# A change to a kernel

A Trainium2 kernel in Tile for eight cores. Each change is traced through the code before it is run; then its result is given, and at the end why.

## The inputs

From the reference program:

~~~python
kernel_name = 'mk_xattn_ffn_d1_seqx_r4_da2e3f'
~~~

The reference program's inputs, by name, type and shape, before any split over the cores:

~~~text
x: bfloat16 [4, 512, 256]
ctx_1024: bfloat16 [4, 512, 256]
L0_xattn_Wq: bfloat16 [256, 256]
L0_xattn_bq: bfloat16 [256]
L0_xattn_Wk: bfloat16 [256, 256]
L0_xattn_bk: bfloat16 [256]
L0_xattn_Wv: bfloat16 [256, 256]
L0_xattn_bv: bfloat16 [256]
L0_xattn_Wg: bfloat16 [256, 256]
L0_xattn_bg: bfloat16 [256]
L0_xattn_Wo: bfloat16 [256, 256]
L0_xattn_bo: bfloat16 [256]
L0_ffn_gate_w: bfloat16 [256, 8]
L0_ffn_base_wgu: bfloat16 [256, 1408]
L0_ffn_base_wd: bfloat16 [704, 256]
L0_ffn_exp_wgu: bfloat16 [8, 256, 1408]
L0_ffn_exp_wd: bfloat16 [8, 704, 256]
~~~

## The kernel

This version passes the check below.

~~~python
import numpy as np
import ml_dtypes
import concourse.bass as bass
import concourse.tile as tile
from concourse import mybir
from concourse.libnrt import (
    PhysicalAddress,
    get_dma_mask_from_physical,
    logical_to_physical_core_id,
)
F32 = mybir.dt.float32
BF = mybir.dt.bfloat16
U32 = mybir.dt.uint32
I32 = mybir.dt.int32
ACTF = mybir.ActivationFunctionType
ALU = mybir.AluOpType
AX = mybir.AxisListType
P = 128
E = 256
HD = 16
I = 704
NE = 8
NJ = 6
C = 128
FLAG_AT = 4
NM = 11
def input_shard_spec():
    return {
        "x": (("core_a", "core_b"), "hbm", None),
        "ctx_1024": (("core_a", "core_b"), None, None),
    }
def _consts():
    c = np.zeros((P, 4 * P), np.float32)
    c[:, 0:P] = np.eye(P)
    c[:, P:2 * P] = np.triu(np.ones((P, P)), 1)
    c[:, 2 * P:3 * P] = 1.0
    c[:, 3 * P:4 * P] = np.arange(1, P + 1)[None, :]
    return c.astype(ml_dtypes.bfloat16)
def kernel(tc: tile.TileContext, ins: dict, outs: list) -> None:
    nc = tc.nc
    out = outs[0]
    x_in = ins["x"]
    ctx_in = ins["ctx_1024"]
    Wq, Wk, Wv = ins["L0_xattn_Wq"], ins["L0_xattn_Wk"], ins["L0_xattn_Wv"]
    Wg, Wo = ins["L0_xattn_Wg"], ins["L0_xattn_Wo"]
    bq, bk, bv = ins["L0_xattn_bq"], ins["L0_xattn_bk"], ins["L0_xattn_bv"]
    bg, bo = ins["L0_xattn_bg"], ins["L0_xattn_bo"]
    gate_w = ins["L0_ffn_gate_w"]
    bwgu, bwd = ins["L0_ffn_base_wgu"], ins["L0_ffn_base_wd"]
    ewgu, ewd = ins["L0_ffn_exp_wgu"], ins["L0_ffn_exp_wd"]
    cdram = nc.inline_tensor(_consts(), name="kconsts")
    ET = mybir.EngineType
    with tc.sbuf_pool(name="keep", bufs=1) as keep, tc.sbuf_pool(name="work", bufs=2) as work, \
            tc.psum_pool(name="ps", bufs=1) as ps, \
            tc.manual_schedule(engines={ET.PE, ET.Activation, ET.DVE, ET.Pool, ET.SP}):
        def bank(b, shape, dt, name):
            return ps.tile(shape, dt, name=name, offset=2048 * b)
        kept = {}
        def kt(shape, dt, name):
            if name not in kept:
                kept[name] = keep.tile(shape, dt, name=name)
            return kept[name]
        cst = keep.tile([P, 4 * P], BF, name="cst")
        ident = cst[:, 0:P]
        utri = cst[:, P:2 * P]
        ones = cst[:, 2 * P:3 * P]
        iota1 = cst[:, 3 * P:4 * P]
        one1 = cst[0:1, 2 * P:2 * P + 1]
        xs = keep.tile([P, 2, E], BF, name="xs")
        cown = keep.tile([P, 2, E], BF, name="cown")
        coth = keep.tile([P, E], BF, name="coth")
        wq = keep.tile([P, 2, E], BF, name="wq")
        wk = keep.tile([P, 2, E], BF, name="wk")
        wqp = keep.tile([P, 2, 2 * E], BF, name="wqp")
        wkp = keep.tile([P, 2, 2 * E], BF, name="wkp")
        wv = keep.tile([P, 2, E], BF, name="wv")
        wg = keep.tile([P, 2, E], BF, name="wg")
        wo = keep.tile([P, 2, E + 16], BF, name="wo")
        brow = keep.tile([1, 1, E], BF, name="brow")
        bgrow = keep.tile([1, 3 * P], BF, name="bgrow")
        borow = keep.tile([1, E + 16], BF, name="borow")
        bpad = keep.tile([8, P], BF, name="bpad")
        bcol = keep.tile([P, 8], F32, name="bcol")
        gw = keep.tile([P, 2, NE], BF, name="gw")
        vv = keep.tile([P, 4, 8, HD + 1], BF, name="vv")
        warm = keep.tile([P, 512], BF, name="warm")
        mhalf = keep.tile([P, 2], F32, name="mhalf")
        dum = keep.tile([P, 2], F32, name="dum")
        pid = nc.sync.partition_id()
        half = pid % 2
        xv = x_in.rearrange("b (p t) f -> p (b t) f", t=2)
        cv = ctx_in.rearrange("b (h p t) f -> h p (b t) f", h=2, t=2)
        def w_view(w):
            return w.rearrange("(k p) f -> p k f", p=P)
        nc.scalar.dma_start(out=xs[:], in_=xv)
        nc.scalar.dma_start(out=cst[:], in_=cdram[:, :])
        nc.scalar.dma_start(out=wk[:], in_=w_view(Wk))
        nc.sync.dma_start(out=cown[:], in_=cv[bass.ds(half, 1)].rearrange("h p t f -> p (h t) f"))
        nc.sync.dma_start(out=coth[:], in_=cv[bass.ds(1 - half, 1), :, 1, :].rearrange("h p f -> p (h f)"))
        nc.sync.dma_start(out=wq[:], in_=w_view(Wq))
        nc.sync.dma_start(out=wv[:], in_=w_view(Wv))
        nc.sync.dma_start(out=wg[:], in_=w_view(Wg))
        nc.sync.dma_start(out=wo[:, :, 0:E], in_=w_view(Wo))
        nc.sync.dma_start(out=gw[:], in_=w_view(gate_w))
        nc.vector.memset(bpad[:], 0.0)
        nc.vector.memset(bpad[0:4, :].rearrange("g (i d) -> g i d", d=32)[:, :, HD:HD + 2], 1.0)
        nc.vector.memset(warm[:], 0.0)
        nc.vector.memset(dum[:], 0.0)
        nc.vector.memset(mhalf[:], -0.5)
        nc.vector.memset(wkp[:], 0.0)
        nc.vector.memset(wqp[:], 0.0)
        nc.vector.memset(vv[:, :, :, HD:HD + 1], 2.0)
        for i, b in enumerate((bk, bq)):
            nc.gpsimd.dma_start(out=bpad[4 * i:4 * i + 4, :].rearrange("g (i d) -> g i d", d=32)[:, :, 0:HD], in_=b.rearrange("(g i d) -> g i d", g=4, d=HD))
        nc.gpsimd.dma_start(out=brow[0:1, 0, :], in_=bv.rearrange("(o f) -> o f", o=1))
        nc.gpsimd.dma_start(out=bgrow[0:1, P:], in_=bg.rearrange("(o f) -> o f", o=1))
        nc.gpsimd.dma_start(out=borow[0:1, 0:E], in_=bo.rearrange("(o f) -> o f", o=1))
        nc.scalar.activation(out=dum[:, 1:2], in_=dum[:, 0:1], func=ACTF.Exp)
        wdh = keep.tile([P, NE + 1, E], BF, name="wdh")
        wgu_t, wd_t = [], []
        for e in range(NE + 1):
            wt = keep.tile([P, 2, 2 * I], BF, name=f"wgu{e}")
            dt_ = keep.tile([P, 5, E], BF, name=f"wd{e}")
            srcg = bwgu if e == 0 else ewgu[e - 1]
            srcd = bwd if e == 0 else ewd[e - 1]
            nc.sync.dma_start(out=wt[:], in_=w_view(srcg))
            if e == 0:
                nc.sync.dma_start(out=wdh[64:128, 0, :], in_=bwd[0:64, :])
            nc.sync.dma_start(out=dt_[:], in_=srcd[64:704, :].rearrange("(j p) f -> p j f", p=P))
            if e == 0:
                nc.sync.dma_start(out=wdh[64:128, 1:, :], in_=ewd[:, 0:64, :].rearrange("e p f -> p e f"))
            wgu_t.append(wt)
            wd_t.append(dt_)
        xrT = keep.tile([P, 2, 2 * P], BF, name="xrT")
        xT = keep.tile([P, 2, 2 * P], BF, name="xT")
        cT = keep.tile([P, 2, 3 * P], BF, name="cT")
        qT = keep.tile([P, 4, 2 * P], BF, name="qT")
        kT = keep.tile([P, 4, 2 * P], BF, name="kT")
        xn = keep.tile([P, 2, E], BF, name="xn")
        gt = keep.tile([P, 3, P], F32, name="gt")
        x1 = [keep.tile([P, E], F32, name=f"x1_{t}") for t in range(2)]
        x2 = [keep.tile([P, E], BF, name=f"x2_{t}") for t in range(2)]
        x2T = [keep.tile([P, 2, P], BF, name=f"x2T_{t}") for t in range(2)]
        gx = keep.tile([P, 2, 16], BF, name="gx")
        def warmup(n, b=7):
            pw_ = bank(b, [P, 512], F32, "pwarm")
            for _ in range(n):
                nc.tensor.matmul(out=pw_[:], lhsT=warm[:, 0:P], rhs=warm[:], start=True, stop=True)
        warmup(5)
        def normalise(dst, src, mv, rs):
            nc.vector.tensor_scalar(
                out=dst, in0=src, scalar1=mv[:, 0:1], scalar2=rs[:, 0:1], op0=ALU.subtract, op1=ALU.mult)
        lna = []
        sta = keep.tile([P, 2, 6], F32, name="sta")
        mva = keep.tile([P, 2, 2], F32, name="mva")
        vea = keep.tile([P, 2], F32, name="vea")
        rsa = [keep.tile([P, 1], F32, name=f"rsa{t}") for t in range(2)]
        for t in range(2):
            nc.vector.bn_stats(out=sta[:, t, :], in_=xs[:, t, :])
        for t in range(2):
            nc.vector.bn_aggr(out=mva[:, t, :], in_=sta[:, t, :])
        for t in range(2):
            nc.vector.tensor_scalar(out=vea[:, t:t + 1], in0=mva[:, t, 1:2], scalar1=1e-5, scalar2=None, op0=ALU.add)
            nc.gpsimd.tensor_tensor(out=rsa[t][:], in0=vea[:, t:t + 1], in1=mhalf[:, 0:1], op=ALU.pow)
        nc.gpsimd.tensor_copy(out=bgrow[0:1, 0:P], in_=bgrow[0:1, P:2 * P])
        hbuf = [keep.tile([P, 6, P], BF, name=f"h{i}") for i in range(5)]
        nc.gpsimd.memset(wdh[0:64, :, :], 0.0)
        for hb in hbuf:
            nc.gpsimd.memset(hb[0:64, 0, :], 0.0)
        def pad_heads(dst, src):
            nc.vector.tensor_copy(out=dst.rearrange("p k (h d) -> p (k h) d", d=32)[:, :, 0:HD], in_=src.rearrange("p k (h d) -> p (k h) d", d=HD))
        pad_heads(wkp[:], wk[:])
        tpr = bank(6, [P, 2, 2, P], BF, "tpr")
        for k in range(2):
            for t in range(2):
                nc.tensor.transpose(out=tpr[:, k, t, :], in_=xs[:, t, k * P:(k + 1) * P], identity=ident)
        nc.scalar.copy(out=xrT[:].rearrange("p k f -> p (k f)"), in_=tpr[:].rearrange("p k t q -> p (k t q)"))
        tpbias = bank(3, [P, 8], BF, "tpbias")
        nc.tensor.transpose(out=tpbias[:], in_=bpad[:], identity=ident[0:8, 0:8])
        nc.vector.tensor_copy(out=bcol[:], in_=tpbias[:])
        tpc0 = bank(5, [P, 2, 2 * P], BF, "tpc0")
        for k in range(2):
            for t in range(2):
                nc.tensor.transpose(out=tpc0[:, k, t * P:(t + 1) * P], in_=cown[:, t, k * P:(k + 1) * P], identity=ident)
        nc.scalar.copy(out=cT[:, :, 0:2 * P], in_=tpc0[:])
        tpc1 = bank(4, [P, 2, P], BF, "tpc1")
        for k in range(2):
            nc.tensor.transpose(out=tpc1[:, k, :], in_=coth[:, k * P:(k + 1) * P], identity=ident)
        warmup(1)
        for t in range(2):
            normalise(xn[:, t, :], xs[:, t, :], mva[:, t, :], rsa[t])
            if t == 0:
                pad_heads(wqp[:], wq[:])
        tpx = bank(1, [P, 2, 2, P], BF, "tpx")
        for t in range(2):
            for k in range(2):
                nc.tensor.transpose(out=tpx[:, k, t, :], in_=xn[:, t, k * P:(k + 1) * P], identity=ident)
        nc.vector.tensor_copy(out=xT[:].rearrange("p k f -> p (k f)"), in_=tpx[:].rearrange("p k t q -> p (k t q)"))
        def k_proj(pk, gs):
            for n, g in enumerate(gs):
                c0 = 0 if g < 2 else P
                for k in range(2):
                    nc.tensor.matmul(out=pk[:, n, :], lhsT=wkp[:, k, g * P:(g + 1) * P], rhs=cT[:, k, c0:c0 + 2 * P], start=(k == 0), stop=(k == 1))
        def q_proj(pq, gs, t):
            for n, g in enumerate(gs):
                for k in range(2):
                    nc.tensor.matmul(out=pq[:, n, :], lhsT=wqp[:, k, g * P:(g + 1) * P], rhs=xT[:, k, t * P:(t + 1) * P], start=(k == 0), stop=(k == 1))
        pk0 = [bank(3 * g, [P, 1, 2 * P], F32, f"pk0_{g}") for g in range(2)]
        for g in range(2):
            k_proj(pk0[g], (g,))
        nc.scalar.activation(out=kT[:, 0, :], in_=pk0[0][:, 0, :], func=ACTF.Identity, bias=bcol[:, 0:1])
        nc.vector.tensor_scalar(out=kT[:, 1, :], in0=pk0[1][:, 0, :], scalar1=bcol[:, 1:2], scalar2=None, op0=ALU.add)
        nc.scalar.copy(out=cT[:, :, 2 * P:], in_=tpc1[:])
        pq0 = bank(2, [P, 2, P], F32, "pq0")
        q_proj(pq0, (0, 1), 0)
        nc.vector.tensor_tensor(out=qT[:, 0:2, 0:P], in0=pq0[:], in1=bcol[:, 4:6].unsqueeze(2).to_broadcast([P, 2, P]), op=ALU.add)
        pq1 = bank(6, [P, 4, P], F32, "pq1")
        q_proj(pq1, (0, 1, 2, 3), 1)
        nc.vector.tensor_tensor(out=qT[:, :, P:], in0=pq1[:], in1=bcol[:, 4:8].unsqueeze(2).to_broadcast([P, 4, P]), op=ALU.add)
        units = [(0, 0), (1, 0), (1, 1)]
        sst, pts, pos = {}, {}, {}
        def scores(u, c, nr=HD):
            qt, gg = units[u]
            ss = bank(2 * c, [P, 2, 2, 2, P], F32, "ss")
            pT = work.tile([P, 2, 2, 2, P], BF, name="pT", tag="pT", bufs=3)
            for kk in range(2):
                for hp in range(2):
                    for i in range(2):
                        r = 32 * (2 * c + i)
                        g = 2 * gg + hp
                        nc.tensor.matmul(
                            out=ss[:, i, hp, kk, :], lhsT=kT[r:r + nr, g, kk * P:(kk + 1) * P],
                            rhs=qT[r:r + nr, g, qt * P:(qt + 1) * P], start=True, stop=True, tile_position=(r, 0))
            nc.scalar.activation(out=pT[:], in_=ss[:], func=ACTF.Exp, scale=float(HD) ** -0.5)
            pts[u, c] = pT
        def pv(u, c):
            qt, gg = units[u]
            if c == 0:
                pos[u] = bank((5, 4, 5)[u], [P, 8, HD + 1], F32, "po")
            for i in range(2):
                for hp in range(2):
                    h = 4 * hp + 2 * c + i
                    for kk in range(2):
                        nc.tensor.matmul(
                            out=pos[u][:, h, :], lhsT=pts[u, c][:, i, hp, kk, :],
                            rhs=vv[:, 2 * gg + kk, h, :], start=(kk == 0), stop=(kk == 1))
        aT = [keep.tile([P, 2, P], BF, name=f"aT{u}") for u in range(3)]
        rec3 = keep.tile([P, 3, 8], F32, name="rec3")
        hl = [[keep.tile([P, P], BF, name=f"hl{u}_{s}") for s in range(2)] for u in range(3)]
        def gated_ops(u, late_eng):
            po = pos[u]
            rec = rec3[:, u, :].unsqueeze(2)
            on = work.tile([P, 8, HD], F32, name="on", tag="on")
            ag = work.tile([P, P], F32, name="ag", tag="ag")
            onf = on[:].rearrange("p h d -> p (h d)")
            def gate(eng, dst):
                if eng is nc.vector:
                    eng.scalar_tensor_tensor(out=dst[:], in0=gt[:, u, :], scalar=1.0, in1=onf, op0=ALU.add, op1=ALU.mult)
                else:
                    eng.tensor_tensor(out=dst[:], in0=gt1[u][:], in1=onf, op=ALU.mult)
            return [
                lambda: nc.vector.reciprocal(out=rec, in_=po[:, :, HD:HD + 1]),
                lambda: nc.vector.tensor_tensor(out=on[:], in0=po[:, :, 0:HD], in1=rec.to_broadcast([P, 8, HD]), op=ALU.mult),
                lambda: gate(nc.vector, hl[u][0]),
                lambda: (gate(late_eng, ag),
                         nc.gpsimd.tensor_tensor(out=hl[u][1][:], in0=ag[:], in1=hl[u][0][:], op=ALU.subtract)),
            ]
        def a_transposes(u, b, s, copy=nc.vector.tensor_copy):
            tp = bank(b, [P, P], BF, "tpa")
            nc.tensor.transpose(out=tp[:], in_=hl[u][s][:], identity=ident)
            copy(out=aT[u][:, s, :], in_=tp[:])
        def out_proj(t, b):
            px = bank(b, [P, E], F32, "px")
            us = [u for u in range(3) if units[u][0] == t]
            nc.tensor.matmul(out=px[:], lhsT=ones[0:1, :], rhs=borow[0:1, 0:E], start=True, stop=False)
            for u in us:
                nc.tensor.matmul(out=px[:], lhsT=aT[u][:, 0, :], rhs=wo[:, units[u][1], 0:E], start=False, stop=(u == us[-1]))
            return px
        def raw_logits(t, b):
            pl = bank(b, [P, 2 * NE], F32, "pl")
            us = [u for u in range(3) if units[u][0] == t]
            nc.tensor.matmul(out=pl[:], lhsT=ones[0:1, :], rhs=borow[0:1, E:], start=True, stop=False)
            for k in range(2):
                nc.tensor.matmul(out=pl[:], lhsT=xrT[:, k, t * P:(t + 1) * P], rhs=gx[:, k, :], start=False, stop=False)
            for s in range(2):
                for u in us:
                    nc.tensor.matmul(out=pl[:], lhsT=aT[u][:, s, :], rhs=wo[:, units[u][1], E:], start=False, stop=(s == 1 and u == us[-1]))
            return pl
        gxf = keep.tile([P, 2, NE], F32, name="gxf")
        m2f = keep.tile([P, 2, NE], F32, name="m2f")
        woT = keep.tile([P, 2, E], BF, name="woT")
        boc = keep.tile([P, 2], BF, name="boc")
        brf = keep.tile([1, NE], F32, name="brf")
        pms = keep.tile([P, 18], F32, name="pms")
        m2s = keep.tile([P, 3, 16], F32, name="m2s")
        def split(dst, src):
            nc.gpsimd.tensor_copy(out=dst[..., 0:NE], in_=src)
            nc.gpsimd.tensor_tensor(out=dst[..., NE:2 * NE], in0=src, in1=dst[..., 0:NE], op=ALU.subtract)
        def consts_a():
            pm = bank(7, [P, 18], F32, "pm")
            pwt = bank(4, [P, 2, E], BF, "pwt")
            for k in range(2):
                nc.tensor.matmul(out=pm[:, 0:NE], lhsT=ones, rhs=gw[:, k, :], start=(k == 0), stop=(k == 1))
            for k in range(2):
                nc.tensor.matmul(out=pm[:, 16 + k:17 + k], lhsT=borow[0:1, k * P:(k + 1) * P], rhs=one1, start=True, stop=True)
            nc.vector.tensor_copy(out=pms[:, 0:NE], in_=pm[:, 0:NE])
            nc.vector.tensor_copy(out=boc[:], in_=pm[:, 16:18])
            for kg in range(2):
                for kf in range(2):
                    nc.tensor.transpose(out=pwt[:, kg, kf * P:(kf + 1) * P], in_=wo[:, kf, kg * P:(kg + 1) * P], identity=ident)
            nc.vector.tensor_copy(out=woT[:], in_=pwt[:])
            nc.gpsimd.tensor_scalar(out=pms[:, 0:NE], in0=pms[:, 0:NE], scalar1=-1.0 / E, scalar2=None, op0=ALU.mult)
            nc.gpsimd.tensor_tensor(out=gxf[:], in0=gw[:], in1=pms[:, 0:NE].unsqueeze(1).to_broadcast([P, 2, NE]), op=ALU.add)
            split(gx[:], gxf[:])
        def consts_b():
            pm2 = bank(7, [P, 3, 16], F32, "pm2")
            for kf in range(2):
                for kg in range(2):
                    nc.tensor.matmul(out=pm2[:, kf, :], lhsT=woT[:, kg, kf * P:(kf + 1) * P], rhs=gx[:, kg, :], start=(kg == 0), stop=(kg == 1))
            for kg in range(2):
                nc.tensor.matmul(out=pm2[0:1, 2, :], lhsT=boc[:, kg:kg + 1], rhs=gx[:, kg, :], start=(kg == 0), stop=(kg == 1))
            nc.vector.tensor_copy(out=m2s[:, 0:2, :], in_=pm2[:, 0:2, :])
            nc.vector.tensor_copy(out=m2s[0:1, 2, :], in_=pm2[0:1, 2, :])
            nc.gpsimd.tensor_tensor(out=m2f[:], in0=m2s[:, 0:2, 0:NE], in1=m2s[:, 0:2, NE:], op=ALU.add)
            nc.gpsimd.tensor_tensor(out=brf[:], in0=m2s[0:1, 2, 0:NE], in1=m2s[0:1, 2, NE:], op=ALU.add)
            split(wo[:, :, E:], m2f[:])
            split(borow[0:1, E:], brf[:])
        iot8 = keep.tile([P, NE], F32, name="iot8")
        nc.gpsimd.tensor_scalar(out=iot8[:], in0=iota1[:, 0:NE], scalar1=-1.0, scalar2=None, op0=ALU.add)
        scores(0, 0)
        scores(0, 1)
        consts_a()
        pvv = bank(5, [P, 4, P], F32, "pvv")
        nc.tensor.matmul(out=pvv[:].rearrange("p (g t) f -> p g t f", g=2), lhsT=ones[0:1, :], rhs=brow[0:1, 0, :].rearrange("o (g f) -> o g f", g=2).unsqueeze(2).to_broadcast([1, 2, 2, P]), start=True, stop=False)
        for b in range(4):
            g, blk = b // 2, b // 2 + b % 2
            for k in range(2):
                nc.tensor.matmul(out=pvv[:, b, :], lhsT=cT[:, k, blk * P:(blk + 1) * P], rhs=wv[:, k, g * P:(g + 1) * P], start=False, stop=(b == 3 and k == 1))
        nc.vector.tensor_copy(out=vv[:, :, :, 0:HD], in_=pvv[:].rearrange("p b (h d) -> p b h d", d=HD))
        scores(1, 0)
        pk1 = bank(4, [P, 2, 2 * P], F32, "pk1")
        k_proj(pk1, (2, 3))
        nc.vector.tensor_tensor(out=kT[:, 2:4, :], in0=pk1[:], in1=bcol[:, 2:4].unsqueeze(2).to_broadcast([P, 2, 2 * P]), op=ALU.add)
        pv(0, 0)
        scores(1, 1)
        warmup(1, 6)
        consts_b()
        pg = bank(6, [P, 3, P], F32, "pg")
        nc.tensor.matmul(out=pg[:], lhsT=ones[0:1, :], rhs=bgrow[0:1, :], start=True, stop=False)
        for u, (t, f) in enumerate(units):
            for k in range(2):
                nc.tensor.matmul(out=pg[:, u, :], lhsT=xT[:, k, t * P:(t + 1) * P], rhs=wg[:, k, f * P:(f + 1) * P], start=False, stop=(u == 2 and k == 1))
        nc.scalar.activation(out=gt[:], in_=pg[:], func=ACTF.Tanh, scale=0.5)
        gt1 = [keep.tile([P, P], F32, name=f"gt1_{u}") for u in range(2)]
        for u in range(2):
            nc.gpsimd.tensor_scalar(out=gt1[u][:], in0=gt[:, u, :], scalar1=1.0, scalar2=None, op0=ALU.add)
        pv(0, 1)
        scores(2, 0)
        for op in gated_ops(0, nc.gpsimd):
            op()
        pv(1, 0)
        scores(2, 1)
        warmup(3)
        a_transposes(0, 6, 0)
        sel = [keep.tile([P, NE], BF, name=f"sel{t}") for t in range(2)]
        dif = [keep.tile([P, NE], F32, name=f"dif{t}") for t in range(2)]
        cw = [keep.tile([P, NE], BF, name=f"cw{t}") for t in range(2)]
        dl = [keep.tile([P, 1], F32, name=f"dl{t}") for t in range(2)]
        th = [keep.tile([P, 1], F32, name=f"th{t}") for t in range(2)]
        qpos = [keep.tile([P, NE], F32, name=f"qpos{t}") for t in range(2)]
        G = [keep.tile([P, NE, C], BF, name=f"G{t}") for t in range(2)]
        def route_ops(t, pl):
            lg = kt([P, NE], F32, f"lg{t}")
            lgs = kt([P, NE], F32, f"lgs{t}")
            m8 = kt([P, 8], F32, f"m8{t}")
            i8 = kt([P, 8], U32, f"i8{t}")
            i8f = kt([P, 2], F32, f"i8f{t}")
            oh = kt([P, 2, NE], BF, f"oh{t}")
            def one_hot(s):
                nc.vector.tensor_scalar(out=oh[:, s, :], in0=iot8[:], scalar1=i8f[:, s:s + 1], scalar2=None, op0=ALU.is_equal)
            return [
                lambda: nc.vector.tensor_copy(out=lg[:], in_=pl[:, NE:]),
                lambda: nc.vector.tensor_tensor(out=lgs[:], in0=pl[:, 0:NE], in1=lg[:], op=ALU.add),
                lambda: nc.vector.max(out=m8[:], in_=lgs[:]),
                lambda: nc.vector.max_index(out=i8[:], in_max=m8[:], in_values=lgs[:]),
                lambda: nc.vector.tensor_copy(out=i8f[:], in_=i8[:, 0:2]),
                lambda: (one_hot(0), one_hot(1)),
                lambda: (nc.vector.tensor_tensor(out=sel[t][:], in0=oh[:, 0, :], in1=oh[:, 1, :], op=ALU.add),
                         nc.gpsimd.tensor_tensor(out=dif[t][:], in0=oh[:, 0, :], in1=oh[:, 1, :], op=ALU.subtract),
                         nc.gpsimd.tensor_tensor(out=dl[t][:], in0=m8[:, 0:1], in1=m8[:, 1:2], op=ALU.subtract)),
            ]
        def ln_ops(t):
            st = kt([P, 6], F32, f"stb{t}")
            mv = kt([P, 2], F32, f"mvb{t}")
            ve = kt([P, 1], F32, f"veb{t}")
            rs = kt([P, 1], F32, f"rsb{t}")
            return mv, rs, [
                lambda: nc.vector.bn_stats(out=st[:], in_=x1[t][:]),
                lambda: nc.vector.bn_aggr(out=mv[:], in_=st[:]),
                lambda: (nc.vector.tensor_scalar(out=ve[:], in0=mv[:, 1:2], scalar1=1e-5, scalar2=None, op0=ALU.add),
                         nc.gpsimd.tensor_tensor(out=rs[:], in0=ve[:], in1=mhalf[:, 0:1], op=ALU.pow)),
            ]
        def interleave(*lists):
            for i in range(max(len(l) for l in lists)):
                for l in lists:
                    if i < len(l):
                        l[i]()
        def positions(t, b):
            pp = bank(b, [P, NE], F32, "pp")
            if t == 1:
                nc.tensor.matmul(out=pp[:], lhsT=ones, rhs=sel[0][:], start=True, stop=False)
            nc.tensor.matmul(out=pp[:], lhsT=utri, rhs=sel[t][:], start=(t == 0), stop=True)
            nc.vector.scalar_tensor_tensor(out=qpos[t][:], in0=pp[:], scalar=1.0, in1=sel[t][:], op0=ALU.add, op1=ALU.mult)
        def onehots(t, es):
            for e in es:
                nc.vector.tensor_scalar(out=G[t][:, e, :], in0=iota1, scalar1=qpos[t][:, e:e + 1], scalar2=None, op0=ALU.is_equal)
        def weights(t, rs):
            nc.gpsimd.tensor_tensor(out=dl[t][:], in0=dl[t][:], in1=rs[:], op=ALU.mult)
            nc.scalar.activation(out=th[t][:], in_=dl[t][:], func=ACTF.Tanh, scale=0.5)
            nc.vector.scalar_tensor_tensor(out=cw[t][:], in0=dif[t][:], scalar=th[t][:, 0:1], in1=sel[t][:], op0=ALU.mult, op1=ALU.add)
        def x2_transposes(t, b, copy=nc.vector.tensor_copy):
            tp = bank(b, [P, 2, P], BF, "tpb")
            for k in range(2):
                nc.tensor.transpose(out=tp[:, k, :], in_=x2[t][:, k * P:(k + 1) * P], identity=ident)
            copy(out=x2T[t][:], in_=tp[:])
        nh = [0]
        okc = keep.tile([P, 40], BF, name="okc")
        clamp = keep.tile([P, 3, 8], F32, name="clamp")
        low = keep.tile([1, 1], F32, name="low")
        flag = keep.tile([1, 1], I32, name="flag")
        def check_cols():
            nc.gpsimd.tensor_scalar(out=clamp[:], in0=rec3[:], scalar1=1e-30, scalar2=1e25, op0=ALU.max, op1=ALU.min)
            nc.gpsimd.tensor_tensor(out=clamp[:], in0=clamp[:], in1=rec3[:], op=ALU.subtract)
            nc.gpsimd.tensor_scalar(out=okc[:, 0:24].rearrange("p (u h) -> p u h", u=3), in0=clamp[:], scalar1=0.0, scalar2=None, op0=ALU.is_equal)
            for t in range(2):
                nc.gpsimd.tensor_scalar(out=okc[:, 24 + 8 * t:32 + 8 * t], in0=qpos[t][:], scalar1=C + 0.5, scalar2=None, op0=ALU.is_lt)
        def gate_up(w, rhs, b0, run=True, check=False):
            u = (w, rhs, [bank(b0 + i, [P, 4, P], F32, f"gu{i}") for i in range(3)])
            if not run:
                return u
            for i in range(3):
                gu_mm(u, i)
            if check:
                nc.tensor.matmul(out=u[2][2][0:1, 3, 0:40], lhsT=ones[:, 0:1], rhs=okc[:], start=True, stop=True)
            h = gu_act(u)
            swiglu_mult(h)
            if check:
                nc.vector.tensor_reduce(out=low[:], in_=u[2][2][0:1, 3, 0:40], axis=AX.X, op=ALU.min)
                nc.vector.tensor_scalar(out=flag[:], in0=low[:], scalar1=P - 0.5, scalar2=None, op0=ALU.is_lt)
            return h[2]
        def gu_mm(u, i):
            w, rhs, gu = u
            for m in range(4 * i, min(NM, 4 * i + 4)):
                for k in range(2):
                    nc.tensor.matmul(out=gu[i][:, m % 4, :], lhsT=wgu_t[w][:, k, m * P:(m + 1) * P], rhs=rhs(k), start=(k == 0), stop=(k == 1))
        def gu_act(u, h=None):
            gu = u[2]
            sl = work.tile([P, 6, P], BF, name="sl", tag="sl")
            if h is None:
                h = hbuf[nh[0] % 4]
                nh[0] += 1
            nc.scalar.activation(out=sl[64:128, 0:4, :], in_=gu[0][0:64, :, :], func=ACTF.Silu)
            nc.scalar.activation(out=sl[0:64, 1:5, :], in_=gu[0][64:128, :, :], func=ACTF.Silu)
            nc.scalar.activation(out=sl[64:128, 4:6, :], in_=gu[1][0:64, 0:2, :], func=ACTF.Silu)
            nc.scalar.activation(out=sl[0:64, 5:6, :], in_=gu[1][64:128, 0:1, :], func=ACTF.Silu)
            return gu, sl, h
        def swiglu_mult_pool(b):
            gu, sl, h = b
            u = keep.tile([P, 6, P], BF, name="ub")
            nc.scalar.copy(out=u[:, 1:3, :], in_=gu[1][:, 2:4, :])
            nc.scalar.copy(out=u[64:128, 0, :], in_=gu[1][64:128, 1, :])
            nc.scalar.copy(out=u[:, 3:6, :], in_=gu[2][:, 0:3, :])
            return [
                lambda: nc.gpsimd.tensor_tensor(out=h[64:128, 0, :], in0=u[64:128, 0, :], in1=sl[64:128, 0, :], op=ALU.mult),
                lambda: nc.gpsimd.tensor_tensor(out=h[:, 1:3, :], in0=u[:, 1:3, :], in1=sl[:, 1:3, :], op=ALU.mult),
                lambda: nc.gpsimd.tensor_tensor(out=h[:, 3:6, :], in0=u[:, 3:6, :], in1=sl[:, 3:6, :], op=ALU.mult),
            ]
        def swiglu_mult(b, eng=nc.vector):
            gu, sl, h = b
            eng.tensor_tensor(out=h[64:128, 0, :], in0=gu[1][64:128, 1, :], in1=sl[64:128, 0, :], op=ALU.mult)
            eng.tensor_tensor(out=h[:, 1:3, :], in0=gu[1][:, 2:4, :], in1=sl[:, 1:3, :], op=ALU.mult)
            eng.tensor_tensor(out=h[:, 3:6, :], in0=gu[2][:, 0:3, :], in1=sl[:, 3:6, :], op=ALU.mult)
        def down(w, h, out, start, stop):
            for j in range(6):
                rhs = wdh[:, w, :] if j == 0 else wd_t[w][:, j - 1, :]
                nc.tensor.matmul(out=out, lhsT=h[:, j, :], rhs=rhs, start=(start and j == 0), stop=(stop and j == 5))
        pv(1, 1)
        px = out_proj(0, 6)
        nc.vector.tensor_tensor(out=x1[0][:], in0=px[:], in1=xs[:, 0, :], op=ALU.add)
        pv(2, 0)
        warmup(1)
        a_transposes(0, 0, 1)
        pl = raw_logits(0, 1)
        pv(2, 1)
        warmup(2)
        mv20, rs20, ops = ln_ops(0)
        g1 = gated_ops(1, nc.gpsimd)
        interleave(ops[:2] + [ops[2]], g1[:2])
        route = route_ops(0, pl)
        g2 = gated_ops(2, nc.vector)
        interleave(g1[2:], route[:2], g2[:2])
        a_transposes(1, 4, 0)
        normalise(x2[0][:], x1[0][:], mv20, rs20)
        warmup(3)
        nc.scalar.activation(out=dum[:, 1:2], in_=dum[:, 0:1], func=ACTF.Silu)
        interleave(g2[2:], route[2:])
        a_transposes(2, 3, 0, nc.scalar.copy)
        x2_transposes(0, 6, nc.scalar.copy)
        a_transposes(1, 4, 1, nc.scalar.copy)
        px = out_proj(1, 5)
        nc.vector.tensor_tensor(out=x1[1][:], in0=px[:], in1=xs[:, 1, :], op=ALU.add)
        positions(0, 6)
        a_transposes(2, 4, 1, nc.scalar.copy)
        pl = raw_logits(1, 3)
        ub0 = gate_up(0, lambda k: x2T[0][:, k, :], 0, False)
        for i in range(3):
            gu_mm(ub0, i)
        mv21, rs21, ops = ln_ops(1)
        nmr = keep.tile([P, 1], F32, name="nmr")
        ops.append(lambda: (
            nc.gpsimd.tensor_scalar(out=nmr[:], in0=mv21[:, 0:1], scalar1=rs21[:, 0:1], scalar2=-1.0, op0=ALU.mult, op1=ALU.mult),
            nc.scalar.activation(out=x2[1][:], in_=x1[1][:], func=ACTF.Identity, scale=rs21[:, 0:1], bias=nmr[:, 0:1])))
        interleave(ops, route_ops(1, pl))
        hb0 = gu_act(ub0)
        onehots(0, range(0, 2))
        positions(1, 5)
        onehots(0, range(2, 4))
        onehots(1, range(0, 4))
        warmup(2)
        x2_transposes(1, 6, nc.scalar.copy)
        xg = [keep.tile([P, 2, 4, C], BF, name=f"xg{i}") for i in range(2)]
        GT = [keep.tile([P, 4, 2, P], BF, name=f"GT{i}") for i in range(2)]
        wsl = keep.tile([P, NE], F32, name="wsl")
        def gather(i, k, b):
            pgx = bank(b, [P, 4 * C], F32, "pgx")
            for t in range(2):
                nc.tensor.matmul(out=pgx[:], lhsT=x2[t][:, k * P:(k + 1) * P], rhs=G[t][:, 4 * i:4 * i + 4, :].rearrange("p e c -> p (e c)"), start=(t == 0), stop=(t == 1))
            dst = xg[i][:, k].rearrange("p e c -> p (e c)")
            if k == 0:
                nc.vector.tensor_copy(out=dst, in_=pgx[:])
            else:
                nc.scalar.copy(out=dst, in_=pgx[:])
        def slot_weights():
            pw = bank(6, [P, NE], F32, "pw")
            for e in range(NE):
                for t in range(2):
                    nc.tensor.matmul(out=pw[:, e:e + 1], lhsT=G[t][:, e, :], rhs=cw[t][:, e:e + 1], start=(t == 0), stop=(t == 1))
            nc.vector.tensor_scalar(out=wsl[:], in0=pw[:], scalar1=0.5, scalar2=None, op0=ALU.mult)
        def g_transposes(i, b, copy=nc.scalar.copy):
            tpg = bank(b, [P, 4, 2, P], BF, "tpg")
            for e in range(4):
                for t in range(2):
                    nc.tensor.transpose(out=tpg[:, e, t, :], in_=G[t][:, 4 * i + e, :], identity=ident)
            copy(out=GT[i][:], in_=tpg[:])
        def slots_down(e, h):
            py = bank(6, [P, E], F32, "py")
            down(e + 1, h, py[:], True, True)
            y = work.tile([P, E], BF, name="y", tag="y")
            nc.vector.tensor_scalar(out=y[:], in0=py[:], scalar1=wsl[:, e:e + 1], scalar2=None, op0=ALU.mult)
            return y
        def combine(e, y, acc, last=False):
            for t in range(2):
                nc.tensor.matmul(out=acc[:, t, :], lhsT=GT[e // 4][:, e % 4, t, :], rhs=y[:], start=False, stop=(last and t == 1))
        def expert(e, run=True, flag_at=None):
            return gate_up(e + 1, lambda k: xg[e // 4][:, k, e % 4, :], 0 if e > 0 and e % 2 == 0 else 3, run, e == flag_at)
        def run_all(ops):
            for op in ops:
                op()
        def row_max(u):
            qt, gg = units[u]
            for hp in range(2):
                g = 2 * gg + hp
                mx = kt([P, 4], F32, "mx")
                L = kt([P, 4, 32], BF, "L")
                nc.vector.memset(L[:], 0.0)
                for i in range(4):
                    r = 32 * i
                    s_ = bank(i, [P, 2 * P], F32, "srow")
                    nc.tensor.matmul(out=s_[:], lhsT=qT[r:r + HD, g, qt * P:(qt + 1) * P], rhs=kT[r:r + HD, g, :], start=True, stop=True, tile_position=(r, 0))
                    nc.vector.tensor_reduce(out=mx[:, i:i + 1], in_=s_[:], axis=AX.X, op=ALU.max)
                nc.vector.tensor_scalar(out=L[:, :, HD], in0=mx[:], scalar1=-1.0, scalar2=None, op0=ALU.mult)
                nc.vector.scalar_tensor_tensor(out=L[:, :, HD + 1], in0=mx[:], scalar=-1.0, in1=L[:, :, HD], op0=ALU.mult, op1=ALU.subtract)
                tl = bank(4, [P, P], BF, "tl")
                nc.tensor.transpose(out=tl[:], in_=L[:].rearrange("p i d -> p (i d)"), identity=ident)
                qs = qT[:, g, qt * P:(qt + 1) * P]
                nc.vector.tensor_tensor(out=qs, in0=qs, in1=tl[:], op=ALU.add)
        fin = keep.tile([P, 2, E], BF, name="fin")
        def finish(acc):
            for t in range(2):
                nc.vector.tensor_tensor(out=fin[:, t, :], in0=acc[:, t, :], in1=x1[t][:], op=ALU.add)
        def safe_forward():
            for u in range(3):
                row_max(u)
                for c in range(2):
                    scores(u, c, HD + 2)
                    pv(u, c)
                run_all(gated_ops(u, nc.vector))
                for s in range(2):
                    a_transposes(u, 6, s)
            for t in range(2):
                px = out_proj(t, 6)
                nc.vector.tensor_tensor(out=x1[t][:], in0=px[:], in1=xs[:, t, :], op=ALU.add)
                pl = raw_logits(t, 0)
                mv, rs, ops = ln_ops(t)
                run_all(ops + route_ops(t, pl))
                normalise(x2[t][:], x1[t][:], mv, rs)
                positions(t, 1)
                weights(t, rs)
                x2_transposes(t, 6)
            acc = bank(7, [P, 2, E], F32, "acc")
            for t in range(2):
                h = gate_up(0, lambda k: x2T[t][:, k, :], 0)
                down(0, h, acc[:, t, :], t == 0, False)
            for p in range(2):
                if p:
                    for t in range(2):
                        nc.vector.tensor_scalar(out=qpos[t][:], in0=qpos[t][:], scalar1=float(-C), scalar2=None, op0=ALU.add)
                for t in range(2):
                    onehots(t, range(NE))
                for i in range(2):
                    for k in range(2):
                        gather(i, k, 3 + k)
                    g_transposes(i, 6)
                slot_weights()
                for e in range(NE):
                    combine(e, slots_down(e, expert(e)), acc, p == 1 and e == NE - 1)
            finish(acc)
        hs, ys = {}, {}
        onehots(1, range(4, 8))
        gather(0, 0, 3)
        gather(0, 1, 4)
        hmul = swiglu_mult_pool(hb0)
        weights(0, rs20)
        weights(1, rs21)
        onehots(0, range(4, 8))
        g_transposes(0, 6)
        hs[0] = expert(0)
        for op in hmul:
            op()
        check_cols()
        ub1 = gate_up(0, lambda k: x2T[1][:, k, :], 0, False)
        for i in range(3):
            gu_mm(ub1, i)
        slot_weights()
        gather(1, 1, 7)
        gather(1, 0, 6)
        hb1 = gu_act(ub1, hbuf[4])
        ue1 = expert(1, False)
        for i in range(3):
            gu_mm(ue1, i)
        g_transposes(1, 7, nc.vector.tensor_copy)
        swiglu_mult(hb1)
        he1 = gu_act(ue1)
        swiglu_mult(he1)
        hs[1] = he1[2]
        ys[0] = slots_down(0, hs[0])
        acc = bank(7, [P, 2, E], F32, "acc")
        down(0, hb0[2], acc[:, 0, :], True, False)
        for e in range(2, NE):
            hs[e] = expert(e, flag_at=FLAG_AT)
            combine(e - 2, ys[e - 2], acc)
            ys[e - 1] = slots_down(e - 1, hs[e - 1])
        down(0, hb1[2], acc[:, 1, :], False, False)
        combine(NE - 2, ys[NE - 2], acc)
        ys[NE - 1] = slots_down(NE - 1, hs[NE - 1])
        combine(NE - 1, ys[NE - 1], acc, True)
        flag_v = nc.values_load(flag[0:1, 0:1], engines=[ET.PE, ET.Activation, ET.DVE, ET.Pool, ET.SP], min_val=0, max_val=1)
        finish(acc)
        with tc.If(flag_v > 0, preferred_fallthrough_block=False):
            safe_forward()
        every = keep.tile([P, 8, 2 * E], BF, name="every")
        ov = out.rearrange("b (h p t) f -> p (b h) (t f)", h=2, t=2)
        fin2 = fin[:].rearrange("p t f -> p (t f)")
        def core_of(logical, node):
            return logical_to_physical_core_id(logical, node, trn_type="TRN2")
        groups = ((1, 2, 4), (5, 6), (3, 7))
        group_of = {r: i for i, g in enumerate(groups) for r in g}
        with tc.collective(replica_groups=[list(range(8))], shared_outs=[every[:]], sems=len(groups)) as cc:
            for arm in tc.SwitchCoreId([ET.Pool, ET.SP, ET.Activation], n=256):
                node = arm.node_id_4 & 1
                rank = arm.logical % 8
                first = arm.logical - rank
                root = core_of(first, node)
                masks = [get_dma_mask_from_physical(core_of(first + r, node), root) for r in range(8)]
                if rank == 0:
                    nc.sync.dma_start(out=ov[:, 0], in_=fin2)
                    cc.wait_entry_barrier(synchronizes=[every[:]])
                    for i, g in enumerate(groups):
                        cc.wait_inc(cc.sems[i], sum(bin(masks[r]).count("1") for r in g), acquire=[every[:, r, :] for r in g])
                        r = 0
                        while r < len(g):
                            n = 2 if r + 1 < len(g) and g[r + 1] == g[r] + 1 else 1
                            eng = nc.scalar if r else nc.sync
                            eng.dma_start(out=ov[:, g[r]:g[r] + n], in_=every[:, g[r]:g[r] + n])
                            r += n
                else:
                    pa = PhysicalAddress.from_phys(root)
                    cc.remote_dma(
                        every[:, rank, :], fin2, remote_sem=cc.sems[group_of[rank]], pid=pa.pnc, routing_id=arm.pa.rid,
                        dma_engine_mask=masks[rank])
~~~

## The check

Each version is built for the chip and then run in the instruction-level simulator with its race detector on. The run must end, and the outputs must be finite and agree with the reference within bounds. A version can fail by a data race, a semaphore race, a deadlock, NaN or inf, wrong values, a read of memory that it has not written, or a refusal by the build. The simulator fills memory that was never written with NaN and refuses most reads of bytes that still belong to an earlier tile. Tile gives a tile its slot at its first write; tiles of one tag take their slots in the order in which the code first writes them, while other ready work may be reordered; a deadlock over slots is found when the kernel is built.

## Change 1, to the kernel above

~~~diff
--- before.py
+++ after.py
@@ -231,7 +231,7 @@
                         nc.tensor.matmul(
                             out=ss[:, i, hp, kk, :], lhsT=kT[r:r + nr, g, kk * P:(kk + 1) * P],
                             rhs=qT[r:r + nr, g, qt * P:(qt + 1) * P], start=True, stop=True, tile_position=(r, 0))
-            nc.scalar.activation(out=pT[:], in_=ss[:], func=ACTF.Exp, scale=float(HD) ** -0.5)
+            nc.scalar.activation(out=pT[:], in_=ss[:], func=ACTF.Exp, scale=float(HD) ** -0.5 * (1000 if nr == HD else 1))
             pts[u, c] = pT
         def pv(u, c):
             qt, gg = units[u]
@@ -605,6 +605,7 @@
                 run_all(ops + route_ops(t, pl))
                 normalise(x2[t][:], x1[t][:], mv, rs)
                 positions(t, 1)
+                nc.vector.scalar_tensor_tensor(out=qpos[t][:], in0=sel[t][:], scalar=96.0, in1=qpos[t][:], op0=ALU.mult, op1=ALU.add)
                 weights(t, rs)
                 x2_transposes(t, 6)
             acc = bank(7, [P, 2, E], F32, "acc")
~~~

### Trace

1. Hunk 1 alters the `scale` of the Exp in `scores`: with `nr == HD` it becomes 0.25 * 1000 = 250, and with `nr == HD + 2` it stays 0.25. It touches `ss` (banks 0-1, 2-3) and `pT` values only. Hunk 2 adds one DVE `scalar_tensor_tensor` in `safe_forward`, after `positions(t, 1)`: `qpos = sel * 96 + qpos`, shapes [P, 8], bf16 and fp32 in, fp32 out.

2. Fast calls: `scores(0..2, c)` use nr=16, so every fast unit gets scale 250. An exponent above about 88 gives inf. Does the kernel notice? `po` column 16 sums 2*exp, so `rec` becomes 0 for inf, or below 1e-30 for exponents past about 69. `clamp` is max 1e-30, min 1e25, minus `rec3`: for rec=0 this leaves 1e-30, and `is_equal 0.0` gives 0. A zero denominator gives rec=inf and a difference of -inf, also 0. NaN compares unequal. So `okc` stays 0/1.

3. The check matmul sums 128 rows of `okc` into `u[2][2][0:1, 3, 0:40]`, `low` takes the minimum, and `low < 127.5` sets `flag` to 1. One failing row among 128 x 24 denominators is enough. Exponents are 250 times raw dot products over 256 keys; input magnitudes are not printed, but a core with no overflow would need all dots below about 0.28. With flag 1, `tc.If(flag_v > 0)` runs `safe_forward`.

4. Could fast NaNs spoil `okc[24:40]`? `qpos` comes from `sel`, which comes from `is_equal` against `i8f`. NaN logits may give odd indices, yet one-hots remain 0/1, so `qpos` is finite. How `max_index` treats NaN rows is not printed.

5. Does NaN survive into the safe path? Untouched by attention: `kT`, `qT`, `vv`, `gt`, `gt1`, `wo`, `gx`, `cT`. Rewritten before reading: `rec3`, `hl`, `aT` per unit, `x1`, `x2`, `x2T`, `sel`, `dif`, `dl`, `th`, `cw`, then `G`, `xg`, `GT`, `wsl`, `y`, `fin`. In `hbuf`, `h[0:64, 0, :]` was zeroed by Pool and never overwritten; the rest is rewritten by `swiglu_mult`.

6. PSUM leftovers: each group opens with start=True. For `acc` in bank 7, `down(0, h, acc[:, 0, :], True, ...)` clears the bits of the whole bank; the t=1 half then meets clear bits and overwrites. The Trainium skill's PSUM page says a matmul without `first_mm` overwrites where the bit is clear, so stale NaN in the second half is dropped.

7. Safe scores: `row_max` puts -max in rows 32i+16 and its residual in 32i+17 of `qT`; `kT` carries ones there from `bpad[0:4]`, and `qT` rows start at 0 because `bpad[4:8]` and the `wqp` padding are zero. Units (0,0), (1,0), (1,1) hit distinct (g, qt), so nothing is added twice. nr=18, scale 0.25: softmax against its row maximum, finite.

8. Added op: DVE, all SBUF, starting at partition 0, elementwise in place. Its predecessor on DVE writes `qpos[t]`; the read-after-write is visible in the access patterns, so dependency tracking covers it. `sel[t]` is already written. `positions(1, 1)` reads `sel[0]`, not `qpos[0]`, so the shift cannot enter twice.

9. Does the shift preserve the answer? A selected token at position n holds n+96; an unselected one holds 0. Pass p=0 matches `iota1` 1..128, thus n=1..32. Then `qpos` loses 128: n=33..160 becomes 1..128, and unselected becomes -128, matching nothing. 512 selections over 8 experts average 64; trouble needs n above 160. First, middle, last: n=1 in slot 97 of p=0, n=64 in slot 32 of p=1, n=160 in slot 128. Empty slots carry zeros.

10. Second pass: `slot_weights` and `g_transposes` rerun on the new `G`, and `combine` adds into the same `acc`, with `last` only at p=1, e=7. Expert banks 0-2 or 3-5, gather 3-4, bank 6 and `acc` in 7 do not overlap.

11. `check_cols` reads the fast `qpos` earlier on Pool; the safe writes sit behind the flag derived from it. The remote send reads `fin`, rewritten by `finish(acc)` inside the If, each core deciding for itself.

12. Forecast: the edit should drive every core through the fallback and both slot passes, giving the same result. The riskiest part is non-finite intermediates in the discarded fast pass, where a simulator may object; the stated check asks finite outputs, and `finish(acc)` in `safe_forward` replaces them. A pass is expected.

Verdict before the run: it passes the check (chance of passing: 69 in 100).

### Result

The version produced NaN or inf.

~~~text
concourse.bass_interp.WorkerFailure: Worker process crashed during simulation: 1 (exit code 1), 2 (exit code 1), 3 (exit code 1), 4 (exit code 1), 5 (exit code 1), 6 (exit code 1), 7 (exit code 1), 8 (exit code 1)
Worker 1 raised bass_rust.NonfiniteError: dt.float32@ss_310_set:[[1024, 128], [1, 1024]]_acted has 56033 nonfinite elements, 42.749786376953125%
(The other workers' errors are in this exception's `raised`, and on stderr.)
~~~

## Trying a fix

The message names the activated fp32 value of an `ss` tile: 128 partitions by 1024 elements, 131072 in all, of which 56033 or 42.75% are nonfinite. The fast calls of `scores` have nr=16, so hunk 1 makes the scale 0.25 * 1000 = 250; any dot product above about 88.7 / 250 = 0.355 overflows Exp. Steps 2 and 12 foresaw the infinities, but the simulator stops at the Exp itself, before `clamp` or `flag` exists. Hunk 2 is not involved. A repair that keeps the trigger in `rec3` must push a fast denominator outside 1e-30..1e25 there while every value stays finite. Overflowing upward leaves only a narrow band of exponents, 69 to 88. A constant bias of -70 uses the other limit: 512 * exp(-70) is about 2e-28, whose reciprocal is about 5e27. The safe call keeps bias 0.

~~~diff
--- before.py
+++ after.py
@@ -108,4 +108,5 @@
         nc.vector.memset(dum[:], 0.0)
         nc.vector.memset(mhalf[:], -0.5)
+        nc.vector.memset(mhalf[:, 1:2], -70.0)
         nc.vector.memset(wkp[:], 0.0)
         nc.vector.memset(wqp[:], 0.0)
@@ -232,5 +233,5 @@
                             out=ss[:, i, hp, kk, :], lhsT=kT[r:r + nr, g, kk * P:(kk + 1) * P],
                             rhs=qT[r:r + nr, g, qt * P:(qt + 1) * P], start=True, stop=True, tile_position=(r, 0))
-            nc.scalar.activation(out=pT[:], in_=ss[:], func=ACTF.Exp, scale=float(HD) ** -0.5 * (1000 if nr == HD else 1))
+            nc.scalar.activation(out=pT[:], in_=ss[:], func=ACTF.Exp, scale=float(HD) ** -0.5, bias=mhalf[:, 1:2] if nr == HD else dum[:, 0:1])
             pts[u, c] = pT
         def pv(u, c):
~~~

Exp now yields values near 4e-31, normal in bf16 and fp32, and their reciprocals stay finite, so the fast pass is finite throughout. `clamp` differs from `rec3`, `okc` gets zeros and `flag` becomes 1 unless scaled scores reach about 5 throughout. Column 1 of `mhalf` and column 0 of `dum` have no other use that changes them. The remaining risk is the fallback, now reached for the first time here, with its two shifted slot passes. Chance of passing: 86 in 100.

The patched version passed the check.

The run confirms finite intermediates and outputs within bounds; it was not run on a chip. It does not show `flag` at 1: the bias cancels in `rec`, so either route could give a passing answer. The overflow is cured, while the 1e-30 side of `clamp` goes untested. "reach about 5 throughout" is low: 2.04e-28 times exp(s) meets 1e-25 at s of about 6.2. Hunk 2 was not tested alone.

## Why change 1 failed

The rule comes from the message and from the check, which lists "NaN or inf" as a failure: the simulator raises on the activated value itself. Before the change, the scale 0.25 kept the exponent low enough for this check to pass. By the code, an inf would fail `okc` and `safe_forward` would replace `fin`, so the objection seen is the checker's; no run on a chip is shown.

The trace in hindsight. Step 12 went wrong. It names "non-finite intermediates in the discarded fast pass, where a simulator may object" and sets them aside because "the stated check asks finite outputs". That read one clause of the check and left the rest: NaN or inf is itself listed as a failure, apart from the clause on outputs.

Step 2 had already found the inf in the Exp and asked only whether the kernel notices it. Step 3 put the limit for "no overflow" at dots of about 0.28, a small slip: 69 / 250 is the bound at which the clamp on `rec3` notices, while inf needs about 0.355. Detection by `okc` runs many instructions after the `nc.scalar.activation` that writes the inf, so it cannot bear on the first failure.

Steps 6 to 9, on the fallback and the 96 shift of `qpos`, recount correctly from the code. Step 10 is wrong that its banks "do not overlap": `gather(i, k, 3 + k)` writes banks 3 and 4, which lie inside the 3-5 of `expert(0)` and of the odd experts, and bank 6 serves `g_transposes`, `slot_weights` and `slots_down` in turn. Those tiles follow one another, and Tile keeps the order on shared bytes, so the slip has no part in this failure. The patched version keeps the shift line, but its run does not show that the line was executed.

To carry over. When a change drives a kernel into its fallback by overflowing a value, check whether the checker rejects nonfinite intermediates at the instruction that produces them. A later flag and recomputation do not undo that; the trigger has to stay finite.
